# A change to a kernel

A Trainium2 kernel in Tile for eight cores. Each change is traced through the code before it is run; then its result is given, and at the end why.

## The inputs

From the reference program:

~~~python
kernel_name = 'mk_perceiver_d1_seqx_r2_034023'
~~~

The reference program's inputs, by name, type and shape, before any split over the cores:

~~~text
x: bfloat16 [32, 32, 512]
ctx_1024: bfloat16 [32, 257, 512]
L0_xattn_Wq: bfloat16 [512, 512]
L0_xattn_bq: bfloat16 [512]
L0_xattn_Wk: bfloat16 [512, 512]
L0_xattn_bk: bfloat16 [512]
L0_xattn_Wv: bfloat16 [512, 512]
L0_xattn_bv: bfloat16 [512]
L0_xattn_Wo: bfloat16 [512, 512]
L0_xattn_bo: bfloat16 [512]
L0_attn_Wqkv: bfloat16 [512, 512]
L0_attn_temp: bfloat16 [16, 1]
L0_attn_Wout: bfloat16 [512, 512]
L0_attn_bout: bfloat16 [512]
L0_ffn_q_w: bfloat16 [1024, 512]
L0_ffn_k_w: bfloat16 [1024, 512]
L0_ffn_v_w: bfloat16 [64, 512, 128]
L0_ffn_o_w: bfloat16 [64, 128, 512]
L0_ffn_sel_v_w: bfloat16 [64, 512]
L0_ffn_sel_o_w: bfloat16 [64, 512]
L0_ffn_route_scale: bfloat16 [1]
~~~

## The kernel

This version passes the check below.

~~~python
from concourse import mybir
F32 = mybir.dt.float32
BF = mybir.dt.bfloat16
I32 = mybir.dt.int32
ALU = mybir.AluOpType
ACTF = mybir.ActivationFunctionType
AX = mybir.AxisListType
ENG = mybir.EngineType
def input_shard_spec():
    b = ("core_a", "core_b", "hbm")
    return {"x": (b, None, None), "ctx_1024": (b, None, None)}
def kernel(tc, ins, outs):
    nc = tc.nc
    x, ctx = ins["x"], ins["ctx_1024"]
    out = outs[0]
    with (
        tc.sbuf_pool(name="sb", bufs=1) as sb,
        tc.sbuf_pool(name="wk", bufs=1) as wk,
        tc.sbuf_pool(name="w2p", bufs=3) as w2p,
        tc.sbuf_pool(name="big", bufs=24) as big,
        tc.psum_pool(name="pX", bufs=1) as pX,
        tc.psum_pool(name="pY", bufs=1) as pY,
        tc.manual_schedule(engines={ENG.PE, ENG.DVE, ENG.Activation, ENG.Pool, ENG.SP}),
    ):
        x_sb = sb.tile([128, 512], BF, name="x_sb")
        c_sb = sb.tile([128, 512], BF, name="c_sb")
        bq4 = sb.tile([4, 128], BF, name="bq4")
        rows = sb.tile([1, 3, 512], BF, name="rows")
        tr_r = sb.tile([1, 17], BF, name="tr_r")
        def load_c(eng, b):
            eng.dma_start(out=c_sb[32 * b : 32 * b + 32, :], in_=ctx[b, 0:32, :])
        nc.sync.dma_start(out=x_sb[:], in_=x[:, :, :].rearrange("b t d -> (b t) d"))
        load_c(nc.scalar, 1)
        load_c(nc.scalar, 2)
        load_c(nc.gpsimd, 3)
        load_c(nc.sync, 0)
        nc.scalar.dma_start(out=bq4[:], in_=ins["L0_xattn_bq"][:].rearrange("(c p) -> c p", p=128))
        nc.scalar.dma_start(out=rows[:, 0, :], in_=ins["L0_xattn_bv"][:].rearrange("(a o) -> a o", a=1))
        nc.scalar.preload_act_table_set("natural_log_exp_and_others")
        wts = {}
        def load(key, n=4, pc=False):
            ts = []
            for g in range(n // 4):
                t = big.tile([128, 4, 512], BF, name="bigw")
                if pc:
                    nc.sync.dma_start(out=t[:].rearrange("p (a c) o -> p a c o", a=2),
                                      in_=ins[key][:, :].rearrange("(a p c) o -> p a c o", a=2, c=2))
                else:
                    nc.sync.dma_start(out=t[:], in_=ins[key][:, :].rearrange("(c p) o -> p c o", p=128)[:, 4 * g : 4 * g + 4, :])
                ts.append(t)
            wts[key] = ts[0] if n == 4 else ts
        load("L0_xattn_Wk", pc=True)
        load("L0_xattn_Wq", pc=True)
        load("L0_xattn_Wv", pc=True)
        load("L0_attn_Wqkv")
        load("L0_xattn_Wo")
        load("L0_attn_Wout")
        selw = sb.tile([128, 512], BF, name="selw")
        nc.sync.dma_start(out=selw[0:64, :], in_=ins["L0_ffn_sel_v_w"][:, :])
        nc.sync.dma_start(out=selw[64:128, :], in_=ins["L0_ffn_sel_o_w"][:, :])
        load("L0_ffn_q_w", 8)
        load("L0_ffn_k_w", 8)
        vw, ow = ins["L0_ffn_v_w"], ins["L0_ffn_o_w"]
        vts, ots = [], []
        for h in range(16):
            t = big.tile([128, 4, 4, 128], BF, name="bigw")
            nc.sync.dma_start(out=t[:].rearrange("p e (a c) q -> p (e a) (c q)", a=2),
                              in_=vw[4 * h : 4 * h + 4].rearrange("e (a p c) q -> p (e a) (c q)", a=2, c=2))
            vts.append(t)
        for half in range(2):
            for h in range(8):
                t = big.tile([128, 8, 256], BF, name="bigw")
                nc.sync.dma_start(out=t[:], in_=ow[8 * h : 8 * h + 8, :, 256 * half : 256 * half + 256].rearrange("e p d -> p e d"))
                ots.append(t)
        ident = sb.tile([128, 132], BF, name="ident")
        idn = ident[:, 0:128]
        bones = ident[:, 128:132]
        eps = sb.tile([128, 1], F32, name="eps")
        zw = sb.tile([128, 512], BF, name="zw")
        mask = sb.tile([128, 32], BF, name="mask")
        ones_r = sb.tile([1, 128], BF, name="ones_r")
        hsel = sb.tile([128, 4], F32, name="hsel")
        ordi = sb.tile([128, 8], I32, name="ordi")
        nc.vector.memset(zw[:], 0.0)
        nc.vector.memset(idn, 1.0)
        nc.vector.memset(eps[:], 1e-5)
        nc.vector.memset(mask[:], 0.0)
        nc.vector.memset(ones_r[:], 1.0)
        nc.gpsimd.affine_select(out=idn, in_=idn, compare_op=ALU.is_equal, fill=0.0, base=0,
                                pattern=[[-1, 128]], channel_multiplier=1)
        for b in range(4):
            nc.gpsimd.affine_select(out=mask[32 * b : 32 * b + 32, :], in_=mask[32 * b : 32 * b + 32, :],
                                    compare_op=ALU.is_ge, fill=-1e30, base=0, pattern=[[-1, 32]], channel_multiplier=1)
        nc.gpsimd.dma_start(out=rows[:, 1, :], in_=ins["L0_xattn_bo"][:].rearrange("(a o) -> a o", a=1))
        nc.gpsimd.dma_start(out=tr_r[:, 0:16], in_=ins["L0_attn_temp"][:, :].rearrange("h a -> a h"))
        nc.gpsimd.dma_start(out=tr_r[:, 16:17], in_=ins["L0_ffn_route_scale"][:].rearrange("(a o) -> a o", a=1))
        nc.gpsimd.dma_start(out=rows[:, 2, :], in_=ins["L0_attn_bout"][:].rearrange("(a o) -> a o", a=1))
        nc.gpsimd.memset(bones, 0.0)
        nc.gpsimd.memset(hsel[:], 0.0)
        for b in range(4):
            nc.gpsimd.memset(ident[32 * b : 32 * b + 32, 128 + b : 129 + b], 1.0)
            nc.gpsimd.memset(hsel[32 * b : 32 * b + 32, b : b + 1], 1.0)
        for e in range(8):
            nc.gpsimd.memset(ordi[:, e : e + 1], e)
        resA = pX.tile([128, 512], F32, name="resA")
        resB = pY.tile([128, 512], F32, name="resB")
        res = [resA[:, 0:256], resB[:, 0:256]]
        spin_t = [resB]
        def spin(n):
            for _ in range(n):
                nc.tensor.matmul(spin_t[0][:], lhsT=zw[:, 0:128], rhs=zw[:], start=True, stop=True)
        def copy(eng, o, i):
            if eng == "v":
                nc.vector.tensor_copy(o, i)
            else:
                nc.scalar.copy(o, i)
        def mm4(o, ls, rs, start=True, stop=True, skip=False):
            for c in range(4):
                nc.tensor.matmul(o, lhsT=ls(c), rhs=rs(c), start=start and c == 0, stop=stop and c == 3,
                                 skip_group_check=skip)
        def halves(t):
            return [t[:, 0:256], t[:, 256:512]]
        def chunk(t, i):
            return t.rearrange("o (a p c) -> o a c p", a=2, c=2)[:, i // 2, i % 2, :]
        class LN:
            def __init__(self, srcs):
                self.srcs = srcs
                st = wk.tile([128, 2, 6], F32, name="st")
                for a in range(2):
                    nc.vector.bn_stats(out=st[:, a, :], in_=srcs[a])
                self.mv = wk.tile([128, 2], F32, name="mv")
                nc.vector.bn_aggr(out=self.mv[:], in_=st[:])
                self.nm = wk.tile([128, 1], F32, name="nmean")
                nc.vector.tensor_scalar(self.nm[:], self.mv[:, 0:1], -1.0, None, ALU.mult)
                lv = wk.tile([128, 1], F32, name="lv")
                nc.scalar.activation(lv[:], self.mv[:, 1:2], ACTF.Ln, bias=eps[:])
                self.rs = wk.tile([128, 1], F32, name="rstd")
                nc.scalar.activation(self.rs[:], lv[:], ACTF.Exp, scale=-0.5)
                self.h = [wk.tile([128, 256], BF, name=f"ln{a}") for a in range(2)]
            def norm(self):
                nb = wk.tile([128, 1], F32, name="nb")
                nc.scalar.activation(nb[:], self.nm[:], ACTF.Copy, scale=self.rs[:])
                nc.scalar.activation(self.h[1][:], self.srcs[1], ACTF.Identity, scale=self.rs[:], bias=nb[:])
                nc.vector.tensor_scalar(self.h[0][:], self.srcs[0], self.mv[:, 0:1], self.rs[:], ALU.subtract, ALU.mult)
            def to(self, dst, pv4):
                for a in range(2):
                    for c in range(2):
                        nc.tensor.transpose(pv4[:, 2 * a + c, :], self.h[a][:].rearrange("t (p c) -> t c p", c=2)[:, c, :], idn)
                nc.vector.tensor_copy(dst[:], pv4)
        with tc.psum_pool(name="pt", bufs=2) as pt:
            def transposes(dst, srcs, eng):
                p = pt.tile([128, 8, 128], BF, name="tp")
                n = len(srcs)
                for i, s in enumerate(srcs):
                    nc.tensor.transpose(p[:, i, :], s, idn)
                pv = p[:, 0:n, :]
                if len(dst.shape) == 4:
                    pv = pv.rearrange("p (a b) t -> p a b t", a=2)
                copy(eng, dst, pv)
            selT = sb.tile([128, 4, 128], BF, name="selT")
            qkT = [sb.tile([128, 4, 8, 128], BF, name=f"qkT{j}") for j in range(2)]
            wqkvT = sb.tile([128, 4, 512], BF, name="wqkvT")
            woutT = sb.tile([128, 4, 512], BF, name="woutT")
            wq_n, wo_n = wts["L0_attn_Wqkv"], wts["L0_attn_Wout"]
            todo = []
            for c in (0, 2):
                todo.append((wqkvT[:, c : c + 2, :].rearrange("p c (a b) -> p (c a) b", a=4),
                             [chunk(wq_n[:, ob, :], cc) for cc in (c, c + 1) for ob in range(4)]))
            for c in (0, 2):
                todo.append((woutT[:, c : c + 2, :].rearrange("p c (a b) -> p (c a) b", a=4),
                             [wo_n[:, ob, 128 * cc : 128 * cc + 128] for cc in (c, c + 1) for ob in range(4)]))
            todo.append((selT[:], [chunk(selw[:], c) for c in range(4)]))
            for j, key in enumerate(("L0_ffn_q_w", "L0_ffn_k_w")):
                for g in range(2):
                    for c in (0, 2):
                        todo.append((qkT[j][:, c : c + 2, 4 * g : 4 * g + 4, :],
                                     [chunk(wts[key][g][:, i, :], cc) for cc in (c, c + 1) for i in range(4)]))
            def fill(engs):
                for e in engs:
                    transposes(*todo.pop(0), e)
            with tc.psum_pool(name="ps1", bufs=1) as ps1:
                s1 = ps1.tile([128, 4, 512], F32, name="s1")
                Wk, Wv, Wq = (wts["L0_xattn_" + n] for n in ("Wk", "Wv", "Wq"))
                spin(6)
                ln1 = LN(halves(x_sb))
                cT = sb.tile([128, 4, 128], BF, name="cT")
                transposes(cT[:], [chunk(c_sb[:], c) for c in range(4)], "v")
                ln1.norm()
                spin(2)
                def premask(r):
                    nc.tensor.matmul(s1[:, r, 0:128].rearrange("t (c k) -> t c k", c=4), lhsT=idn,
                                     rhs=mask[:].unsqueeze(1).broadcast_to([128, 4, 32]), start=True, stop=True)
                h1T = sb.tile([128, 4, 128], BF, name="h1T")
                kT = sb.tile([128, 4, 128], BF, name="kT")
                for co in range(4):
                    mm4(s1[:, 0, 128 * co : 128 * co + 128], lambda c: Wk[:, c, 128 * co : 128 * co + 128], lambda c: cT[:, c, :])
                nc.scalar.copy(kT[:], s1[:, 0, :])
                ln1.to(h1T, pt.tile([128, 8, 128], BF, name="tp")[:, 0:4, :])
                nc.tensor.matmul(resA[:].rearrange("p (c t) -> p c t", c=4), lhsT=bq4[:],
                                 rhs=ident[0:4, 0:4].unsqueeze(2).broadcast_to([4, 4, 128]), start=True, stop=True)
                premask(1)
                premask(2)
                premask(3)
                spin(1)
                for co in range(4):
                    cs = slice(128 * co, 128 * co + 128)
                    mm4(resA[:, cs], lambda c: Wq[:, c, cs], lambda c: h1T[:, c, :], start=False, skip=True)
                premask(0)
                qT = sb.tile([128, 4, 128], BF, name="qT")
                nc.scalar.copy(qT[:], resA[:])
                spin(1)
                for c in range(4):
                    for b in range(4):
                        for r in range(4):
                            nc.tensor.matmul(s1[32 * b : 32 * b + 32, r, 32 * c : 32 * c + 32],
                                             lhsT=qT[32 * r : 32 * r + 32, c, 32 * b : 32 * b + 32],
                                             rhs=kT[32 * r : 32 * r + 32, c, 32 * b : 32 * b + 32], start=False, stop=True,
                                             tile_position=(32 * r, 32 * b), skip_group_check=True)
                lg = s1[:, :, 0:128].rearrange("t r (c k) -> t r c k", c=4)
                sh = [128, 2, 4, 32]
                mx = wk.tile([128, 4, 4], F32, name="mx")
                df = wk.tile([128, 4, 4, 32], F32, name="df")
                ex = sb.tile([128, 4, 4, 32], BF, name="ex1")
                at = sb.tile([128, 4, 4, 32], BF, name="at1")
                exT = sb.tile([128, 4, 4, 32], BF, name="exT")
                sm = wk.tile([128, 4, 4], F32, name="sm1")
                rc = wk.tile([128, 4, 4], F32, name="rc1")
                S = [slice(0, 2), slice(2, 4)]
                nc.tensor.matmul(resA[:], lhsT=ones_r[:], rhs=rows[:, 0, :], start=True, stop=False)
                mm4(resA[:], lambda c: cT[:, c, :], lambda c: Wv[:, c, :], start=False)
                v_sb = sb.tile([128, 512], BF, name="v_sb")
                for s in S:
                    nc.vector.tensor_reduce(mx[:, s, :], lg[:, s], AX.X, ALU.max)
                for s in S:
                    nc.vector.tensor_tensor(df[:, s], lg[:, s], mx[:, s, :].unsqueeze(3).broadcast_to(sh), ALU.subtract)
                    nc.scalar.activation(ex[:, s], df[:, s], ACTF.Exp, scale=32 ** -0.5)
                nc.scalar.copy(v_sb[:], resA[:])
                fill("a")
                spin(2)
                tbp = pt.tile([128, 8, 128], BF, name="tp")[:].rearrange("p a b -> p (a b)").bitcast(F32)[:, 0:17]
                nc.tensor.matmul(tbp, lhsT=ones_r[:], rhs=tr_r[:], start=True, stop=True)
                trb = sb.tile([128, 17], F32, name="trb")
                nc.scalar.copy(trb[:], tbp)
                hselt = sb.tile([128, 4, 4], F32, name="hselt")
                nc.gpsimd.tensor_tensor(hselt[:], trb[:, 0:16].rearrange("p (c h) -> p c h", c=4),
                                        hsel[:].unsqueeze(1).broadcast_to([128, 4, 4]), ALU.mult)
                for a in range(2):
                    nc.tensor.matmul(res[a], lhsT=ones_r[:], rhs=rows[:, 1, 256 * a : 256 * a + 256], start=True, stop=False)
                    nc.tensor.matmul(res[a], lhsT=idn, rhs=halves(x_sb)[a], start=False, stop=False)
                fill("a")
                def half_sum(s):
                    nc.vector.tensor_reduce(sm[:, s, :], ex[:, s], AX.X, ALU.add)
                    nc.vector.reciprocal(rc[:, s, :], sm[:, s, :])
                def half_norm(s):
                    nc.vector.tensor_tensor(at[:, s], ex[:, s], rc[:, s, :].unsqueeze(3).broadcast_to(sh), ALU.mult)
                def half_tr(s):
                    nc.vector.transpose(exT[:, s].rearrange("p r c q -> p (r c q)"), at[:, s].rearrange("p r c k -> p (r c k)"))
                half_sum(S[0])
                half_norm(S[0])
                half_sum(S[1])
                half_tr(S[0])
                half_norm(S[1])
                half_tr(S[1])
                for r in range(4):
                    for c in range(4):
                        for b in range(4):
                            h = 4 * c + r
                            nc.tensor.matmul(s1[32 * r : 32 * r + 32, b, 128 + 32 * c : 160 + 32 * c],
                                             lhsT=v_sb[32 * b : 32 * b + 32, 32 * h : 32 * h + 32],
                                             rhs=exT[32 * b : 32 * b + 32, r, c, :], start=True, stop=True,
                                             tile_position=(32 * b, 32 * r), skip_group_check=True)
                oT = sb.tile([128, 4, 128], BF, name="oT")
                avv = s1[:, :, 128:256].rearrange("p b (c q) -> p c b q", c=4)
                oTv = oT[:].rearrange("p c (b q) -> p c b q", b=4)
                nc.scalar.copy(oTv[:, :, 2:4], avv[:, :, 2:4])
                nc.vector.tensor_copy(oTv[:, :, 0:2], avv[:, :, 0:2])
                fill("va")
                Wo = wts["L0_xattn_Wo"]
                for a in range(2):
                    mm4(res[a], lambda c: oT[:, c, :], lambda c: Wo[:, c, 256 * a : 256 * a + 256], start=False)
            with tc.psum_pool(name="pm", bufs=3, reuse_waits="tile") as pm, tc.psum_pool(name="ph", bufs=1, reuse_waits="tile") as ph:
                def ph_tile(spinning):
                    t = ph.tile([128, 512], F32, name="hT")
                    spin_t[0] = t
                    return t[:] if spinning else t[:].bitcast(BF)[:, 0:512].rearrange("p (i t) -> p i t", i=4)
                ph_tile(True)
                ln2 = LN(res)
                fill("v")
                spin(2)
                ln2.norm()
                fill("va")
                h2T = sb.tile([128, 4, 128], BF, name="h2T")
                ln2.to(h2T, ph_tile(False))
                ph_tile(True)
                wnat = pm.tile([128, 512], F32, name="mm")
                mm4(wnat[:], lambda c: h2T[:, c, :], lambda c: wqkvT[:, c, :])
                w2n = sb.tile([128, 512], BF, name="w2n")
                nc.scalar.activation(w2n[:], wnat[:], ACTF.Square)
                wp = pm.tile([128, 4, 128], F32, name="mm")
                smp = pm.tile([128, 512], F32, name="mm")
                ssp = smp[:, 0:16]
                for co in range(4):
                    if co == 3:
                        for c in range(4):
                            nc.tensor.matmul(ssp[:, 4 * c : 4 * c + 4], lhsT=w2n[:, 128 * c : 128 * c + 128], rhs=bones, start=True, stop=True)
                    mm4(wp[:, co, :], lambda c: wqkvT[:, c, 128 * co : 128 * co + 128], lambda c: h2T[:, c, :])
                w2T = sb.tile([128, 4, 128], BF, name="w2T")
                nc.scalar.activation(w2T[:], wp[:], ACTF.Square)
                wpc = wk.tile([128, 4, 128], BF, name="wpc")
                nc.scalar.copy(wpc[:], wp[:])
                l2p = smp[:, 16:32]
                ssm = wk.tile([128, 16], F32, name="ssm")
                nc.vector.tensor_scalar(ssm[:], ssp, 1e-24, None, ALU.max)
                rn = wk.tile([128, 16], F32, name="rn")
                nc.vector.reciprocal(rn[:], ssm[:])
                R = wk.tile([128, 16, 4], BF, name="R")
                nc.vector.tensor_tensor(R[:].rearrange("p (c b) h -> p c b h", c=4),
                                        rn[:].rearrange("p (c b) -> p c b", c=4).unsqueeze(3).broadcast_to([128, 4, 4, 4]),
                                        hselt[:].unsqueeze(2).broadcast_to([128, 4, 4, 4]), ALU.mult)
                spin(4)
                for c in range(4):
                    for b in range(4):
                        nc.tensor.matmul(l2p[32 * b : 32 * b + 32, 4 * c : 4 * c + 4], lhsT=w2T[:, c, 32 * b : 32 * b + 32],
                                         rhs=R[:, 4 * c + b, :], start=True, stop=True, skip_group_check=True)
                nm = wk.tile([128, 1], F32, name="nm")
                nc.vector.tensor_reduce(nm[:], l2p, AX.X, ALU.max, negate=True)
                e2 = wk.tile([128, 16], F32, name="e2")
                s2 = wk.tile([128, 1], F32, name="s2")
                nc.scalar.activation(e2[:], l2p, ACTF.Exp, bias=nm[:], accum_out=s2[:])
                e2r = sb.tile([128, 16, 32], BF, name="e2r")
                for g in range(2):
                    gs = slice(8 * g, 8 * g + 8)
                    nc.scalar.activation(e2r[:, gs, :], l2p[:, gs].unsqueeze(2).broadcast_to([128, 8, 32]), ACTF.Exp, bias=nm[:])
                r2 = wk.tile([128, 1], F32, name="r2")
                nc.vector.reciprocal(r2[:], s2[:])
                idr = wk.tile([128, 132], BF, name="idr")
                nc.vector.tensor_scalar(idr[:], ident[:], r2[:], None, ALU.mult)
                Pib = wk.tile([128, 16, 4], BF, name="Pib")
                nc.vector.tensor_tensor(Pib[:], e2[:].unsqueeze(2).broadcast_to([128, 16, 4]),
                                        idr[:, 128:132].unsqueeze(1).broadcast_to([128, 16, 4]), ALU.mult)
                fill("a")
                spin(3)
                pib = pm.tile([128, 4, 128], F32, name="mm")
                sd = smp[:, 64:80]
                dd = smp[:, 80:96]
                for c in range(4):
                    lw = e2r[:, 4 * c : 4 * c + 4, :].rearrange("t h d -> t (h d)")
                    nc.tensor.matmul(sd[:, 4 * c : 4 * c + 4], lhsT=lw, rhs=idr[:, 128:132], start=True, stop=True)
                    nc.tensor.matmul(pib[:, c, :], lhsT=lw, rhs=idr[:, 0:128], start=True, stop=True)
                for c in range(4):
                    for r in range(4):
                        h = 4 * c + r
                        nc.tensor.matmul(dd[32 * r : 32 * r + 32, 4 * c : 4 * c + 4], lhsT=w2n[:, 32 * h : 32 * h + 32],
                                         rhs=Pib[:, h, :], start=True, stop=True, tile_position=(0, 32 * r), skip_group_check=True)
                for a in range(2):
                    nc.tensor.matmul(res[a], lhsT=ones_r[:], rhs=rows[:, 2, 256 * a : 256 * a + 256], start=False, stop=False, skip_group_check=True)
                fill("a")
                spin(4)
                u = wk.tile([128, 4, 128], BF, name="u")
                se = wk.tile([128, 16], F32, name="se")
                den = wk.tile([128, 16], F32, name="den")
                rden = wk.tile([128, 16], F32, name="rden")
                coef = wk.tile([128, 16], F32, name="coef")
                o2T = sb.tile([128, 4, 128], BF, name="o2T")
                def u_half(g):
                    s = slice(2 * g, 2 * g + 2)
                    nc.vector.tensor_tensor(u[:, s, :], pib[:, s, :], wpc[:, s, :], ALU.mult)
                def o2_half(g):
                    nc.vector.tensor_tensor(o2T[:, 2 * g : 2 * g + 2, :].rearrange("p c (b n) -> p (c b) n", b=4),
                                            u[:, 2 * g : 2 * g + 2, :].rearrange("p c (b n) -> p (c b) n", b=4),
                                            coef[:, 8 * g : 8 * g + 8].unsqueeze(2).broadcast_to([128, 8, 32]), ALU.mult)
                nc.vector.tensor_scalar(se[:], sd, 1e-8, None, ALU.add)
                nc.vector.tensor_tensor(den[:], dd, se[:], ALU.add)
                u_half(0)
                nc.vector.reciprocal(rden[:], den[:])
                u_half(1)
                nc.vector.scalar_tensor_tensor(coef[:], se[:], -1.0, rden[:], ALU.mult, ALU.mult)
                o2_half(0)
                o2_half(1)
                for g in range(2):
                    for a in range(2):
                        for c in (2 * g, 2 * g + 1):
                            nc.tensor.matmul(res[a], lhsT=o2T[:, c, :], rhs=woutT[:, c, 256 * a : 256 * a + 256],
                                             start=False, stop=c == 3, skip_group_check=True)
                ln3 = LN(res)
                fill("v")
                spin(2)
                ln3.norm()
                fill("va")
                h3T = sb.tile([128, 4, 128], BF, name="h3T")
                ln3.to(h3T, ph_tile(False))
                zp = pm.tile([128, 16, 8], F32, name="mm")
                mm4(zp[:], lambda c: h3T[:, c, :], lambda c: selT[:, c, :])
                ez = wk.tile([128, 16, 8], F32, name="ez")
                nc.scalar.activation(ez[:], zp[:], ACTF.Exp, scale=-1.0)
                gate = sb.tile([128, 16, 8], F32, name="gate")
                a_ = wk.tile([128, 16, 8], F32, name="ra")
                nc.vector.tensor_scalar(a_[:], ez[:], 2.4e17, 1.0, ALU.min, ALU.add)
                la = wk.tile([128, 16, 8], F32, name="rla")
                nc.scalar.activation(la[:], a_[:], ACTF.Ln)
                sg = wk.tile([128, 16, 8], F32, name="rsg")
                nc.scalar.activation(sg[:], la[:], ACTF.Exp, scale=-1.0)
                def route(j):
                    s = slice(8 * j, 8 * j + 8)
                    sh = [128, 8, 8]
                    def tl(nm, shape=sh, dt=F32):
                        return wk.tile(shape, dt, name=f"{nm}{j}")
                    def bc(t):
                        return t[:].unsqueeze(2).broadcast_to(sh)
                    key = tl("rkey")
                    nc.vector.tensor_scalar(key[:].bitcast(I32), a_[:, s, :].bitcast(I32), -8, None, ALU.bitwise_and)
                    yield
                    nc.vector.tensor_tensor(key[:].bitcast(I32), key[:].bitcast(I32),
                                            ordi[:].unsqueeze(1).broadcast_to(sh), ALU.bitwise_or)
                    yield
                    m1, m2 = tl("rm1", [128, 8]), tl("rm2", [128, 8])
                    f1, f2 = tl("rf1"), tl("rf2")
                    nc.vector.tensor_reduce(m1[:], key[:], AX.X, ALU.min)
                    yield
                    nc.vector.tensor_tensor(f1[:], key[:], bc(m1), ALU.is_equal)
                    yield
                    k2 = tl("rk2")
                    nc.vector.scalar_tensor_tensor(k2[:], f1[:], 1e30, key[:], ALU.mult, ALU.add)
                    yield
                    nc.vector.tensor_reduce(m2[:], k2[:], AX.X, ALU.min)
                    yield
                    nc.vector.tensor_tensor(f2[:], key[:], bc(m2), ALU.is_le)
                    sm_, pm_, q_ = tl("rsm", [128, 8]), tl("rpm", [128, 8]), tl("rq", [128, 8])
                    nc.vector.tensor_tensor(sm_[:], m1[:], m2[:], ALU.add)
                    yield
                    nc.vector.tensor_tensor(pm_[:], m1[:], m2[:], ALU.mult)
                    G = tl("rG")
                    nc.vector.tensor_tensor(G[:], f2[:], sg[:, s, :], ALU.mult)
                    yield
                    nc.vector.scalar_tensor_tensor(sm_[:], pm_[:], 1e-9, sm_[:], ALU.mult, ALU.max)
                    yield
                    nc.vector.reciprocal(q_[:], sm_[:])
                    yield
                    nc.vector.scalar_tensor_tensor(q_[:], q_[:], trb[:, 16:17], pm_[:], ALU.mult, ALU.mult)
                    yield
                    nc.vector.tensor_tensor(gate[:, s, :], G[:], bc(q_), ALU.mult)
                    yield
                for _ in zip(route(0), route(1)):
                    pass
                x2h = sb.tile([128, 256], F32, name="x2h")
                nc.scalar.copy(x2h[:], res[1])
                qkh = [sb.tile([128, 8, 128], BF, name=f"qk{j}") for j in range(2)]
                def proj(j, g):
                    p = pm.tile([128, 4, 128], F32, name="mm")
                    for i in range(4):
                        mm4(p[:, i, :], lambda c: qkT[j][:, c, 4 * g + i, :], lambda c: h3T[:, c, :])
                    copy("a", qkh[j][:, 4 * g : 4 * g + 4, :], p[:])
                for j in range(2):
                    for g in range(2):
                        proj(j, g)
                        fill("a"[: len(todo)])
                assert not todo
        with (
            tc.psum_pool(name="pc", bufs=1, reuse_waits="tile") as pc,
            tc.psum_pool(name="pv", bufs=2, reuse_waits="tile") as pv,
        ):
            vg = sb.tile([128, 8, 128], BF, name="vg")
            nv = [0]
            vb3 = pY.tile([128, 512], F32, name="resB")
            def v_head(h, then=None, mid=None):
                acc = w2p.tile([128, 4, 128], F32, name="vacc")
                for g in range(2):
                    p = vb3 if nv[0] % 3 == 2 else pv.tile([128, 512], F32, name="vps")
                    nv[0] += 1
                    mm4(p[:], lambda c: h3T[:, c, :], lambda c: vts[2 * h + g][:, :, c, :])
                    if g == 0 and then:
                        then()
                    if g == 1 and mid:
                        mid()
                    for i in range(4):
                        e = 4 * g + i
                        gsc = gate[:, h, e : e + 1]
                        src = p[:, 128 * i : 128 * i + 128]
                        slot = (0, 1, 0, 1, 2, 3, 0, 1)[e]
                        dst = acc[:, slot, :]
                        if e in (0, 4, 5):
                            nc.scalar.activation(dst, src, ACTF.Copy, scale=gsc)
                        elif e == 1:
                            nc.vector.tensor_scalar(dst, src, gsc, None, ALU.mult)
                        else:
                            nc.vector.scalar_tensor_tensor(dst, src, gsc, dst, ALU.mult, ALU.add)
                nc.gpsimd.tensor_tensor(acc[:, 0:2, :], acc[:, 0:2, :], acc[:, 2:4, :], ALU.add)
                nc.gpsimd.tensor_tensor(vg[:, h, :], acc[:, 0, :], acc[:, 1, :], ALU.add)
            GA = sb.tile([128, 8, 8, 32], BF, name="GA")
            GT = sb.tile([128, 8, 8, 32], BF, name="GT")
            gobc = sb.tile([128, 8, 8, 4, 32], BF, name="gobc")
            def ga(h):
                nc.vector.tensor_tensor(GA[:, h, :, :], ex3[:, h, :].unsqueeze(1).broadcast_to([128, 8, 32]),
                                        gp[:, h, :].unsqueeze(2).broadcast_to([128, 8, 32]), ALU.mult)
            def gt(g):
                s = slice(2 * g, 2 * g + 2)
                nc.vector.transpose(GT[:, s].rearrange("p h e k -> p (h e k)"), GA[:, s].rearrange("p h e k -> p (h e k)"))
            def ctx_pair(g, engs):
                ps = [pc.tile([128, 2, 256], F32, name=f"cx{b}") for b in range(4)]
                for i in range(2):
                    h = 2 * g + i
                    for b in range(4):
                        nc.tensor.matmul(ps[b][:, i, :], lhsT=vg[32 * b : 32 * b + 32, h, :],
                                         rhs=GT[32 * b : 32 * b + 32, h].rearrange("p e q -> p (e q)"),
                                         start=True, stop=True, tile_position=(32 * b, 0), skip_group_check=True)
                for b in range(4):
                    copy(engs[b], gobc[:, 2 * g : 2 * g + 2, :, b, :].rearrange("p h e q -> p (h e) q"),
                         ps[b][:].rearrange("p h (e q) -> p (h e) q", e=8))
            lg3 = pc.tile([128, 2, 256], F32, name="cx0")[:, 0, :].rearrange("t (h k) -> t h k", h=8)
            def logits3():
                for h in range(8):
                    for b in range(4):
                        nc.tensor.matmul(lg3[32 * b : 32 * b + 32, h, :], lhsT=qkh[0][:, h, 32 * b : 32 * b + 32],
                                         rhs=qkh[1][:, h, 32 * b : 32 * b + 32], start=True, stop=True, skip_group_check=True)
            ex3 = wk.tile([128, 8, 32], BF, name="ex3")
            def softmax3():
                mx3 = wk.tile([128, 8], F32, name="mx3")
                nc.vector.tensor_reduce(mx3[:], lg3, AX.X, ALU.max)
                df3 = wk.tile([128, 8, 32], F32, name="df3")
                nc.vector.tensor_tensor(df3[:], lg3, mx3[:].unsqueeze(2).broadcast_to([128, 8, 32]), ALU.subtract)
                nc.scalar.activation(ex3[:], df3[:], ACTF.Exp, scale=128 ** -0.5)
            v_head(0, logits3, softmax3)
            v_head(1)
            sm3 = wk.tile([128, 8], F32, name="sm3")
            nc.vector.tensor_reduce(sm3[:], ex3[:], AX.X, ALU.add)
            rc3 = wk.tile([128, 8], F32, name="rc3")
            nc.vector.reciprocal(rc3[:], sm3[:])
            gp = wk.tile([128, 8, 8], BF, name="gp")
            nc.vector.tensor_tensor(gp[:], gate[:, 8:16, :], rc3[:].unsqueeze(2).broadcast_to([128, 8, 8]), ALU.mult)
            v_head(2)
            ga(0)
            ga(1)
            v_head(3)
            gt(0)
            v_head(4)
            ctx_pair(0, "avaa")
            ga(2)
            ga(3)
            v_head(5)
            gt(1)
            v_head(6)
            ctx_pair(1, "avaa")
            ga(4)
            ga(5)
            v_head(7)
            gt(2)
            ga(6)
            ga(7)
            gt(3)
            cuts = [(0, 256), (256, 512)]
            every = [sb.tile([128, 8, b - a], BF, name=f"every{a}") for a, b in cuts]
            mine = [sb.tile([128, b - a], BF, name=f"mine{a}") for a, b in cuts]
            accs = [res[0], vb3[:, 0:256]]
            def o_head(j, h):
                a, b = cuts[j]
                for e in range(8):
                    nc.tensor.matmul(accs[j], lhsT=gobc[:, h, e].rearrange("p b q -> p (b q)"), rhs=ots[8 * j + h][:, e, :],
                                     start=j > 0 and h == 0 and e == 0, stop=h == 7 and e == 7, skip_group_check=True)
            def publish(j):
                a, b = cuts[j]
                if j == 0:
                    nc.vector.tensor_copy(mine[j][:], accs[j])
                else:
                    nc.vector.tensor_tensor(mine[j][:], accs[j], x2h[:], ALU.add)
                with tc.collective(replica_groups=[list(range(8))], shared_outs=[every[j][:]], sems=1) as cc:
                    (recv,) = cc.sems
                    inc = cc.remote_dma_broadcast_einops(every[j][:], mine[j][:], remote_sem=recv, repeat="R p f -> S p R f")
                    cc.wait_inc(recv, inc, acquire=[every[j][:]])
                nc.sync.dma_start(out=out[:, :, a:b].rearrange("(r b) t d -> (b t) r d", r=8), in_=every[j][:])
            o_head(0, 0)
            o_head(0, 1)
            ctx_pair(2, "avaa")
            o_head(0, 2)
            o_head(0, 3)
            ctx_pair(3, "avav")
            for h in range(4, 8):
                o_head(0, h)
            publish(0)
            for h in range(8):
                o_head(1, h)
            publish(1)
~~~

## The check

Each version is built for the chip and then run in the instruction-level simulator with its race detector on. The run must end, and the outputs must be finite and agree with the reference within bounds. A version can fail by a data race, a semaphore race, a deadlock, NaN or inf, wrong values, a read of memory that it has not written, or a refusal by the build. The simulator fills memory that was never written with NaN and refuses most reads of bytes that still belong to an earlier tile. Tile gives a tile its slot at its first write; tiles of one tag take their slots in the order in which the code first writes them, while other ready work may be reordered; a deadlock over slots is found when the kernel is built. The race detector takes semaphore waits and drains, with what follows from them, as order. Queue order serves between TensorE's matmuls and transposes, except in the row-tile case below; on another engine it does not order a compute instruction's write after an earlier compute instruction's read, whatever the distance. It also counts as data races, when nothing orders them, two engines on one PSUM bank and 32-partition quadrant, reads included; two matmuls from different row tiles of one tiling mode into one bank and quadrant; and two Pool instructions in which different Q7 cores both read or both write the same 16 partitions, the cores being counted from each operand's start partition. A wait on an engine's compute instruction covers its earlier compute instructions. Most reads of SBUF or PSUM bytes last written under another tensor's name are refused, padding included.

## Change 1, to the kernel above

~~~diff
--- before.py
+++ after.py
@@ -27,13 +27,8 @@
         bq4 = sb.tile([4, 128], BF, name="bq4")
         rows = sb.tile([1, 3, 512], BF, name="rows")
         tr_r = sb.tile([1, 17], BF, name="tr_r")
-        def load_c(eng, b):
-            eng.dma_start(out=c_sb[32 * b : 32 * b + 32, :], in_=ctx[b, 0:32, :])
         nc.sync.dma_start(out=x_sb[:], in_=x[:, :, :].rearrange("b t d -> (b t) d"))
-        load_c(nc.scalar, 1)
-        load_c(nc.scalar, 2)
-        load_c(nc.gpsimd, 3)
-        load_c(nc.sync, 0)
+        nc.scalar.dma_start(out=c_sb[:].rearrange("(b t) d -> b t d", b=4), in_=ctx[:, 0:32, :])
         nc.scalar.dma_start(out=bq4[:], in_=ins["L0_xattn_bq"][:].rearrange("(c p) -> c p", p=128))
         nc.scalar.dma_start(out=rows[:, 0, :], in_=ins["L0_xattn_bv"][:].rearrange("(a o) -> a o", a=1))
         nc.scalar.preload_act_table_set("natural_log_exp_and_others")
@@ -75,6 +70,8 @@
         ident = sb.tile([128, 132], BF, name="ident")
         idn = ident[:, 0:128]
         bones = ident[:, 128:132]
+        ones32 = sb.tile([128, 32], BF, name="ones32")
+        nc.gpsimd.memset(ones32[:], 1.0)
         eps = sb.tile([128, 1], F32, name="eps")
         zw = sb.tile([128, 512], BF, name="zw")
         mask = sb.tile([128, 32], BF, name="mask")
@@ -179,29 +176,27 @@
                 for e in engs:
                     transposes(*todo.pop(0), e)
             with tc.psum_pool(name="ps1", bufs=1) as ps1:
-                s1 = ps1.tile([128, 4, 512], F32, name="s1")
+                s1 = [ps1.tile([128, 2, 512], F32, name=f"s1{i}") for i in range(2)]
                 Wk, Wv, Wq = (wts["L0_xattn_" + n] for n in ("Wk", "Wv", "Wq"))
                 spin(6)
                 ln1 = LN(halves(x_sb))
                 cT = sb.tile([128, 4, 128], BF, name="cT")
                 transposes(cT[:], [chunk(c_sb[:], c) for c in range(4)], "v")
                 ln1.norm()
-                spin(2)
                 def premask(r):
-                    nc.tensor.matmul(s1[:, r, 0:128].rearrange("t (c k) -> t c k", c=4), lhsT=idn,
+                    nc.tensor.matmul(s1[r // 2][:, r % 2, 0:128].rearrange("t (c k) -> t c k", c=4), lhsT=idn,
                                      rhs=mask[:].unsqueeze(1).broadcast_to([128, 4, 32]), start=True, stop=True)
+                for r in (1, 2, 3):
+                    premask(r)
+                spin(1)
                 h1T = sb.tile([128, 4, 128], BF, name="h1T")
                 kT = sb.tile([128, 4, 128], BF, name="kT")
                 for co in range(4):
-                    mm4(s1[:, 0, 128 * co : 128 * co + 128], lambda c: Wk[:, c, 128 * co : 128 * co + 128], lambda c: cT[:, c, :])
-                nc.scalar.copy(kT[:], s1[:, 0, :])
+                    mm4(s1[0][:, 0, 128 * co : 128 * co + 128], lambda c: Wk[:, c, 128 * co : 128 * co + 128], lambda c: cT[:, c, :])
+                nc.scalar.copy(kT[:], s1[0][:, 0, :])
                 ln1.to(h1T, pt.tile([128, 8, 128], BF, name="tp")[:, 0:4, :])
                 nc.tensor.matmul(resA[:].rearrange("p (c t) -> p c t", c=4), lhsT=bq4[:],
                                  rhs=ident[0:4, 0:4].unsqueeze(2).broadcast_to([4, 4, 128]), start=True, stop=True)
-                premask(1)
-                premask(2)
-                premask(3)
-                spin(1)
                 for co in range(4):
                     cs = slice(128 * co, 128 * co + 128)
                     mm4(resA[:, cs], lambda c: Wq[:, c, cs], lambda c: h1T[:, c, :], start=False, skip=True)
@@ -209,14 +204,15 @@
                 qT = sb.tile([128, 4, 128], BF, name="qT")
                 nc.scalar.copy(qT[:], resA[:])
                 spin(1)
-                for c in range(4):
-                    for b in range(4):
-                        for r in range(4):
-                            nc.tensor.matmul(s1[32 * b : 32 * b + 32, r, 32 * c : 32 * c + 32],
-                                             lhsT=qT[32 * r : 32 * r + 32, c, 32 * b : 32 * b + 32],
-                                             rhs=kT[32 * r : 32 * r + 32, c, 32 * b : 32 * b + 32], start=False, stop=True,
-                                             tile_position=(32 * r, 32 * b), skip_group_check=True)
-                lg = s1[:, :, 0:128].rearrange("t r (c k) -> t r c k", c=4)
+                for g in range(2):
+                    for c in range(4):
+                        for b in range(4):
+                            for r in (2 * g, 2 * g + 1):
+                                nc.tensor.matmul(s1[g][32 * b : 32 * b + 32, r % 2, 32 * c : 32 * c + 32],
+                                                 lhsT=qT[32 * r : 32 * r + 32, c, 32 * b : 32 * b + 32],
+                                                 rhs=kT[32 * r : 32 * r + 32, c, 32 * b : 32 * b + 32], start=False, stop=True,
+                                                 tile_position=(32 * r, 32 * b), skip_group_check=True)
+                lg = [t[:, :, 0:128].rearrange("t r (c k) -> t r c k", c=4) for t in s1]
                 sh = [128, 2, 4, 32]
                 mx = wk.tile([128, 4, 4], F32, name="mx")
                 df = wk.tile([128, 4, 4, 32], F32, name="df")
@@ -230,9 +226,9 @@
                 mm4(resA[:], lambda c: cT[:, c, :], lambda c: Wv[:, c, :], start=False)
                 v_sb = sb.tile([128, 512], BF, name="v_sb")
                 for s in S:
-                    nc.vector.tensor_reduce(mx[:, s, :], lg[:, s], AX.X, ALU.max)
+                    nc.vector.tensor_reduce(mx[:, s, :], lg[s.start // 2], AX.X, ALU.max)
                 for s in S:
-                    nc.vector.tensor_tensor(df[:, s], lg[:, s], mx[:, s, :].unsqueeze(3).broadcast_to(sh), ALU.subtract)
+                    nc.vector.tensor_tensor(df[:, s], lg[s.start // 2], mx[:, s, :].unsqueeze(3).broadcast_to(sh), ALU.subtract)
                     nc.scalar.activation(ex[:, s], df[:, s], ACTF.Exp, scale=32 ** -0.5)
                 nc.scalar.copy(v_sb[:], resA[:])
                 fill("a")
@@ -265,16 +261,15 @@
                     for c in range(4):
                         for b in range(4):
                             h = 4 * c + r
-                            nc.tensor.matmul(s1[32 * r : 32 * r + 32, b, 128 + 32 * c : 160 + 32 * c],
+                            nc.tensor.matmul(s1[b // 2][32 * r : 32 * r + 32, b % 2, 128 + 32 * c : 160 + 32 * c],
                                              lhsT=v_sb[32 * b : 32 * b + 32, 32 * h : 32 * h + 32],
                                              rhs=exT[32 * b : 32 * b + 32, r, c, :], start=True, stop=True,
                                              tile_position=(32 * b, 32 * r), skip_group_check=True)
                 oT = sb.tile([128, 4, 128], BF, name="oT")
-                avv = s1[:, :, 128:256].rearrange("p b (c q) -> p c b q", c=4)
                 oTv = oT[:].rearrange("p c (b q) -> p c b q", b=4)
-                nc.scalar.copy(oTv[:, :, 2:4], avv[:, :, 2:4])
-                nc.vector.tensor_copy(oTv[:, :, 0:2], avv[:, :, 0:2])
-                fill("va")
+                for i, eng in enumerate("va"):
+                    copy(eng, oTv[:, :, 2 * i : 2 * i + 2], s1[i][:, :, 128:256].rearrange("p b (c q) -> p c b q", c=4))
+                fill("v")
                 Wo = wts["L0_xattn_Wo"]
                 for a in range(2):
                     mm4(res[a], lambda c: oT[:, c, :], lambda c: Wo[:, c, 256 * a : 256 * a + 256], start=False)
@@ -284,9 +279,9 @@
                     spin_t[0] = t
                     return t[:] if spinning else t[:].bitcast(BF)[:, 0:512].rearrange("p (i t) -> p i t", i=4)
                 ph_tile(True)
+                fill("a")
                 ln2 = LN(res)
                 fill("v")
-                spin(2)
                 ln2.norm()
                 fill("va")
                 h2T = sb.tile([128, 4, 128], BF, name="h2T")
@@ -300,14 +295,13 @@
                 smp = pm.tile([128, 512], F32, name="mm")
                 ssp = smp[:, 0:16]
                 for co in range(4):
-                    if co == 3:
-                        for c in range(4):
-                            nc.tensor.matmul(ssp[:, 4 * c : 4 * c + 4], lhsT=w2n[:, 128 * c : 128 * c + 128], rhs=bones, start=True, stop=True)
                     mm4(wp[:, co, :], lambda c: wqkvT[:, c, 128 * co : 128 * co + 128], lambda c: h2T[:, c, :])
                 w2T = sb.tile([128, 4, 128], BF, name="w2T")
                 nc.scalar.activation(w2T[:], wp[:], ACTF.Square)
                 wpc = wk.tile([128, 4, 128], BF, name="wpc")
                 nc.scalar.copy(wpc[:], wp[:])
+                for c in range(4):
+                    nc.tensor.matmul(ssp[:, 4 * c : 4 * c + 4], lhsT=w2n[:, 128 * c : 128 * c + 128], rhs=bones, start=True, stop=True)
                 l2p = smp[:, 16:32]
                 ssm = wk.tile([128, 16], F32, name="ssm")
                 nc.vector.tensor_scalar(ssm[:], ssp, 1e-24, None, ALU.max)
@@ -317,7 +311,7 @@
                 nc.vector.tensor_tensor(R[:].rearrange("p (c b) h -> p c b h", c=4),
                                         rn[:].rearrange("p (c b) -> p c b", c=4).unsqueeze(3).broadcast_to([128, 4, 4, 4]),
                                         hselt[:].unsqueeze(2).broadcast_to([128, 4, 4, 4]), ALU.mult)
-                spin(4)
+                spin(3)
                 for c in range(4):
                     for b in range(4):
                         nc.tensor.matmul(l2p[32 * b : 32 * b + 32, 4 * c : 4 * c + 4], lhsT=w2T[:, c, 32 * b : 32 * b + 32],
@@ -333,50 +327,48 @@
                     nc.scalar.activation(e2r[:, gs, :], l2p[:, gs].unsqueeze(2).broadcast_to([128, 8, 32]), ACTF.Exp, bias=nm[:])
                 r2 = wk.tile([128, 1], F32, name="r2")
                 nc.vector.reciprocal(r2[:], s2[:])
-                idr = wk.tile([128, 132], BF, name="idr")
-                nc.vector.tensor_scalar(idr[:], ident[:], r2[:], None, ALU.mult)
+                br = wk.tile([128, 4], BF, name="br")
+                nc.vector.tensor_scalar(br[:], bones, r2[:], None, ALU.mult)
                 Pib = wk.tile([128, 16, 4], BF, name="Pib")
                 nc.vector.tensor_tensor(Pib[:], e2[:].unsqueeze(2).broadcast_to([128, 16, 4]),
-                                        idr[:, 128:132].unsqueeze(1).broadcast_to([128, 16, 4]), ALU.mult)
-                fill("a")
-                spin(3)
-                pib = pm.tile([128, 4, 128], F32, name="mm")
+                                        br[:].unsqueeze(1).broadcast_to([128, 16, 4]), ALU.mult)
+                idr = wk.tile([128, 128], BF, name="idr")
+                nc.vector.tensor_scalar(idr[:], idn, r2[:], None, ALU.mult)
                 sd = smp[:, 64:80]
                 dd = smp[:, 80:96]
+                for dst, w in ((sd, None), (dd, w2n)):
+                    for c in range(4):
+                        for r in range(4):
+                            h = 4 * c + r
+                            nc.tensor.matmul(dst[32 * r : 32 * r + 32, 4 * c : 4 * c + 4],
+                                             lhsT=w[:, 32 * h : 32 * h + 32] if w else ones32[:], rhs=Pib[:, h, :],
+                                             start=True, stop=True, tile_position=(0, 32 * r), skip_group_check=True)
+                pib = pm.tile([128, 4, 128], F32, name="mm")
                 for c in range(4):
-                    lw = e2r[:, 4 * c : 4 * c + 4, :].rearrange("t h d -> t (h d)")
-                    nc.tensor.matmul(sd[:, 4 * c : 4 * c + 4], lhsT=lw, rhs=idr[:, 128:132], start=True, stop=True)
-                    nc.tensor.matmul(pib[:, c, :], lhsT=lw, rhs=idr[:, 0:128], start=True, stop=True)
-                for c in range(4):
-                    for r in range(4):
-                        h = 4 * c + r
-                        nc.tensor.matmul(dd[32 * r : 32 * r + 32, 4 * c : 4 * c + 4], lhsT=w2n[:, 32 * h : 32 * h + 32],
-                                         rhs=Pib[:, h, :], start=True, stop=True, tile_position=(0, 32 * r), skip_group_check=True)
+                    nc.tensor.matmul(pib[:, c, :], lhsT=e2r[:, 4 * c : 4 * c + 4, :].rearrange("t h d -> t (h d)"), rhs=idr[:],
+                                     start=True, stop=True)
                 for a in range(2):
                     nc.tensor.matmul(res[a], lhsT=ones_r[:], rhs=rows[:, 2, 256 * a : 256 * a + 256], start=False, stop=False, skip_group_check=True)
-                fill("a")
-                spin(4)
-                u = wk.tile([128, 4, 128], BF, name="u")
+                fill("aa")
+                spin(1)
                 se = wk.tile([128, 16], F32, name="se")
                 den = wk.tile([128, 16], F32, name="den")
                 rden = wk.tile([128, 16], F32, name="rden")
                 coef = wk.tile([128, 16], F32, name="coef")
                 o2T = sb.tile([128, 4, 128], BF, name="o2T")
-                def u_half(g):
-                    s = slice(2 * g, 2 * g + 2)
-                    nc.vector.tensor_tensor(u[:, s, :], pib[:, s, :], wpc[:, s, :], ALU.mult)
-                def o2_half(g):
-                    nc.vector.tensor_tensor(o2T[:, 2 * g : 2 * g + 2, :].rearrange("p c (b n) -> p (c b) n", b=4),
-                                            u[:, 2 * g : 2 * g + 2, :].rearrange("p c (b n) -> p (c b) n", b=4),
-                                            coef[:, 8 * g : 8 * g + 8].unsqueeze(2).broadcast_to([128, 8, 32]), ALU.mult)
+                wc = wk.tile([128, 4, 128], F32, name="wc")
                 nc.vector.tensor_scalar(se[:], sd, 1e-8, None, ALU.add)
                 nc.vector.tensor_tensor(den[:], dd, se[:], ALU.add)
-                u_half(0)
                 nc.vector.reciprocal(rden[:], den[:])
-                u_half(1)
                 nc.vector.scalar_tensor_tensor(coef[:], se[:], -1.0, rden[:], ALU.mult, ALU.mult)
-                o2_half(0)
-                o2_half(1)
+                for g in range(2):
+                    s = slice(2 * g, 2 * g + 2)
+                    nc.vector.tensor_tensor(wc[:, s, :].rearrange("p c (b n) -> p (c b) n", b=4),
+                                            wpc[:, s, :].rearrange("p c (b n) -> p (c b) n", b=4),
+                                            coef[:, 8 * g : 8 * g + 8].unsqueeze(2).broadcast_to([128, 8, 32]), ALU.mult)
+                for g in range(2):
+                    s = slice(2 * g, 2 * g + 2)
+                    nc.vector.tensor_tensor(o2T[:, s, :], pib[:, s, :], wc[:, s, :], ALU.mult)
                 for g in range(2):
                     for a in range(2):
                         for c in (2 * g, 2 * g + 1):
@@ -384,7 +376,7 @@
                                              start=False, stop=c == 3, skip_group_check=True)
                 ln3 = LN(res)
                 fill("v")
-                spin(2)
+                spin(1)
                 ln3.norm()
                 fill("va")
                 h3T = sb.tile([128, 4, 128], BF, name="h3T")
~~~

### Trace

1. Hunks in order.
 - Context load: four DMAs become one ACT DMA into `c_sb` viewed as [4, 32, 512].
 - `ones32` [128, 32] BF is added, with a Pool memset.
 - `s1` (four banks) becomes two tiles, `s10` and `s11`, of two banks each. The premasks of 1, 2, 3 move ahead of the K projection, and `spin(2)` becomes `spin(1)`.
 - The logits loop is regrouped by `g`, and the reads of `lg` follow the split.
 - The AV matmuls and the `oT` copies are re-indexed, and one fill moves past the pool boundary.
 - `spin(2)` after `ln2` goes.
 - The `ssp` matmuls move after the `wp` group, and one spin shrinks.
 - `idr` shrinks to [128, 128], and `br` and `wc` are new. `sd` now comes from `ones32` and `Pib`, and `pib` comes after it.
 - `u` goes, and the order of the two products changes.
 - The spin before `ln3.norm()` shrinks.

2. Context load. `c_sb[:].rearrange("(b t) d -> b t d", b=4)` has steps of 32 rows, one row and one element. Does the second dim step partitions? Yes, by one row. The Trainium skill's DMA page warns that an SBUF-side pattern whose non-leading dim steps whole partitions mis-addresses on the chip.
 Its example is `(k p) f -> p k f`, whose dims do not join in order. Here 4 steps of 32 rows and 32 steps of one row are exactly one run of 128 rows, so the pair folds into a partition dim of 128 with no gap.
 The source `ctx[:, 0:32, :]` has the same element order, b then t then d, so the values match on the flat reading. Whether the builder folds the destination is not in the printed lines. This stays open as the main risk.

3. Who else writes or reads `c_sb`? Only this DMA writes it, and only the transposes through `chunk(c_sb[:], c)` read it. On the flat reading rows 0 to 127 are all covered: b=0 gives 0..31, b=1 gives 32..63, and b=3 gives 96..127. One DMA means one completion to wait for, which Tile generates.

4. PSUM space. `pX` 1, `pY` 1, `pt` 2 and `ps1` 2+2 make 8 banks. After `ps1` closes, `pm` 3 and `ph` 1 replace its 4. It fits.

5. Premask and K projection. Premask r writes `s1[r // 2]`, bank `r % 2`: r=1 goes to `s10` bank 1, r=2 to `s11` bank 0, r=3 to `s11` bank 1. K uses `s10` bank 0 columns 0:512. Could K's `start=True` clear premask bits? The zero region is one bank, and bank 0 holds no premask yet.
 `premask(0)` comes after `nc.scalar.copy(kT[:], s1[0][:, 0, :])`, and Tile orders that write after that read. It clears bank 0 and sets columns 0:128, so the logits add to the mask. `mask` and `idn` are produced by DVE and Pool earlier in the code.

6. Logits row tiles. For g=0, r is 0, 1 and the targets are `s10` banks 0, 1. For g=1, r is 2, 3 and the targets are `s11` banks 0, 1. The row tile is 32r, so each bank sees one 32-row tile and no two row tiles meet. The last trip, c=3, b=3, r=3, writes partitions 96:128, columns 96:128 of `s11` bank 1. DVE may reduce `s10` while PE fills `s11`; those are different banks.

7. AV. `s1[b // 2]` at `b % 2` with row tile 32b again gives one row tile per bank. Its `start=True` clears bits, but the logits were read before `exT` existed, since `exT` comes from `ex` through `df`. DVE copies `s10` (b 0, 1) into `oTv[:, :, 0:2]` and ACT copies `s11` into 2:4. Shapes are [128, 4, 2, 32] on both sides and the banks are disjoint.

8. Fill count. `todo` holds 2+2+1+8 = 13. The fills are a, a, v, a, v, va, aa, v, va = 12, and the first `proj` takes the last, so `assert not todo` holds. `wqkvT` is items 0, 1, done before `wnat`. `woutT` is items 2, 3, done by the fill after `ph_tile(True)`. `selT` is item 4, before `zp`. `qkT[0]` is items 5 to 8, before `proj(0, 0)`. Item 12 feeds only `proj(1, 1)`.

9. The first `ph_tile(True)` now has no spin before `ph_tile(False)`, so its tile is never written. Does it hold the single `hT` slot? A slot is given at first write, so it takes none. The next tile is written by `ln2.to`, and the third by `spin(3)`. Nothing reads the first.

10. `pm` rotation. `wnat`, `wp`, `smp`, then `pib` into the slot of `wnat`, whose only reader is the `w2n` Square. `zp` follows into that of `wp`, read by `w2T` and `wpc`. `smp` is last read in `den`, ahead of the `proj` tiles. No cycle appears.

11. `sd` and `dd`. The `sd` matmuls no longer read `e2r`, since `Pib` needs only `e2` and `br`. ACT may still be reading `l2p` for `e2r` when PE writes `smp[:, 64:80]` in the same bank. Is that a bank conflict? Both are slices of the one tile `smp`, and Tile serialises any same-bank pair of two engines within a tensor, so the PE write waits for the ACT reads. The same closes the DVE reads.

12. Values. Old `sd` was the sum over t of `e2r * r2 * bones`; new `sd` is the sum of `Pib = e2 * br`, the same up to bf16 rounding, repeated over 32 rows. Each target is `dst[32r : 32r+32, 4c : 4c+4]`, with c and r covering all sixteen blocks. In `w[...] if w else ones32[:]`, `None` picks `ones32`; `w2n` as a tile object is taken as true. `o2T = pib * (wpc * coef)` equals the earlier product reordered. DVE has one PSUM input there.

13. `ssp` later: it is written before `ssm` reads it. Each small group is a single start/stop matmul, so cleared bits harm nothing.

14. SBUF bytes per partition, padded to 32: `big` 98304, `w2p` 6144, `sb` about 90848, `wk` about 14336 with `wc` at 2048. The sum is 209632 against about 212,800, and the change adds about 1.1 KB. It fits with about 3,200 bytes left.

15. Weighing. Banks, bits, slots, fills and values close. The riskiest access is the folded-partition write to `c_sb`. It closes if the `b` and `t` dims are taken as one run of 128 rows, as their steps allow. Were they not, most rows of `c_sb` would be read unwritten. The forecast is a pass, with that reservation.

Verdict before the run: it passes the check (chance of passing: 66 in 100).

### Result

The version read memory that it had not written, or went out of bounds.

~~~text
concourse.bass_interp.WorkerFailure: Worker process crashed during simulation: 1 (exit code 1), 2 (exit code 1), 3 (exit code 1), 4 (exit code 1), 5 (exit code 1), 6 (exit code 1), 7 (exit code 1), 8 (exit code 1)
Worker 1 raised ValueError: c_sb_115: access pattern [[16384, 4], [1, 16384]] at element offset 0, with 2-byte elements, spans bytes [0, 32768) of each partition, counted from the tensor's first byte there, but the tensor's bytes there are [0, 1024). On trn2 a run past the end does not wrap into the next partition: it lands on whatever is allocated after the tensor in the same one. Keep the access inside the tensor, or allocate one tensor that covers the whole range
(The other workers' errors are in this exception's `raised`, and on stderr.)
~~~

## Trying a fix

Step 2 named this risk, but its fold does not happen. In `[[16384, 4], [1, 16384]]`, 16384 is 32 rows times 512, so `b` alone steps partitions; `t d` runs 32768 bytes inside one, where `c_sb` has 1024. Each transfer below keeps 32 rows in dim 0, one per batch.

~~~diff
--- before.py
+++ after.py
@@ -29,5 +29,6 @@
         tr_r = sb.tile([1, 17], BF, name="tr_r")
         nc.sync.dma_start(out=x_sb[:], in_=x[:, :, :].rearrange("b t d -> (b t) d"))
-        nc.scalar.dma_start(out=c_sb[:].rearrange("(b t) d -> b t d", b=4), in_=ctx[:, 0:32, :])
+        for b in range(4):
+            nc.scalar.dma_start(out=c_sb[32 * b : 32 * b + 32, :], in_=ctx[b, 0:32, :])
         nc.scalar.dma_start(out=bq4[:], in_=ins["L0_xattn_bq"][:].rearrange("(c p) -> c p", p=128))
         nc.scalar.dma_start(out=rows[:, 0, :], in_=ins["L0_xattn_bv"][:].rearrange("(a o) -> a o", a=1))
~~~

Each DMA now takes 32 rows through dim 0 and 512 elements, 1024 bytes, inside each. The four slices cover partitions 0 to 127 once, and the context load stays on the ACT queue. Tile makes the transposes wait for all four. No tile or slot is added. What remains is a second fault the early stop hid, perhaps in the unwritten `hT` tile or the `sd` writes beside ACT reads; steps 9 and 11 make both unlikely. Chance of passing: 85 in 100.

The patched version passed the check.

The pass confirms that the destination pattern was the fault and that no other hunk fails this check; none of them was tested alone, and the patched version was not run on a chip. The patch cures the fault: each slice takes its 32 partitions from dim 0. It gives up the single context DMA, one part of the change, and keeps all four on the ACT queue.

## Why change 1 failed

The Trainium skill's DMA page gives the rule that decides the case: on the SBUF side only dim 0 selects partitions, and later dims run inside that partition's row. Before the change `load_c` sliced `c_sb` by 32 rows per DMA, so dim 0 walked the partitions. A chip would be harmed too: the page records, as measured on trn2, that such a pattern builds, runs and puts the data into unrelated SBUF bytes.

The trace in hindsight. Step 2 went wrong. It found that the second dim steps partitions and cited the DMA page's warning, then set it aside with "the pair folds into a partition dim of 128 with no gap". Nothing checked supported that fold, though the step did leave it open as the main risk. The rule turns on the position of the dim; whether the flat steps join does not enter. With b as its own leading dim of 4, t is a later dim that steps a whole row of `c_sb`, which shows the overrun before any run.

Step 2's contrast with `(k p) f -> p k f` gave no exemption: the dims of that example indeed do not join in order, but in each pattern a later dim steps whole partitions. Step 3's coverage of rows 0 to 127 rested on the flat reading, and step 15 repeated it as the closing argument. Step 15's fallback, rows read unwritten, would come after the write's own refusal.

To carry over. When several per-block DMAs are merged into one by splitting the partition dim of the SBUF side, check that dim 0 alone still walks every partition; a later dim that steps a whole row runs along the same partition, even if the flat steps would join.
